# Patch mixer, output projection stage: completion semaphores of the Wout slab loads and the waits that consume them

A Trainium2 kernel in raw Bass, reviewed for correctness before it was run.

## The reference

~~~python
import numpy as np
import jax
import jax.numpy as jnp
def _softmax(x, axis=-1):
    return jax.nn.softmax(x, axis=axis)
def _gelu(x):
    return jax.nn.gelu(x, approximate=True)
def _silu(x):
    return jax.nn.silu(x)
def _sigmoid(x):
    return jax.nn.sigmoid(x)
def _layernorm(x, axis=-1, eps=1e-05):
    m = jnp.mean(x, axis=axis, keepdims=True)
    v = jnp.var(x, axis=axis, keepdims=True)
    return (x - m) / jnp.sqrt(v + eps)
def _scatter_add(tgt, idx, src, axis=0):
    return tgt.at[idx].add(src)
def _segment_sum(src, seg, n):
    return jax.ops.segment_sum(src, seg, n)
kernel_name = 'mk_conv_preact_d4_conv_nhwc16_r4_50ad56'
def setup_inputs(seed: int=0):
    np.random.seed(seed)
    _w = jnp.asarray
    def _rec_inputs():
        import jax
        import jax.numpy as jnp
        _gk = jax.random.key(seed)
        x = -0.0003929 + 0.9999 * jax.random.normal(jax.random.fold_in(_gk, 1), (4, 128, 128, 16), jnp.float32)
        return x
    x = _rec_inputs()
    def _L0_conv_setup():
        import jax, jax.numpy as jnp
        import numpy as np
        ORDER = 8
        IN_DIM = 16
        OUT_DIM = 16
        B, L1, L2 = (4, 128, 128)
        key = jax.random.key(seed)
        k1, k2, k3, k4 = jax.random.split(key, 4)
        scale = 1.0 / ORDER
        x = jax.random.normal(k1, (B, L1, L2, IN_DIM), dtype=jnp.float32)
        h0 = jax.random.normal(k2, (IN_DIM, OUT_DIM, 1, 1), dtype=jnp.float32) * scale
        numerators = jax.random.normal(k3, (4, IN_DIM, OUT_DIM, ORDER, ORDER), dtype=jnp.float32) * scale
        denumerator = jax.random.normal(k4, (IN_DIM, OUT_DIM, ORDER, ORDER), dtype=jnp.float32) * scale
        return {'x': x, 'h0': h0, 'numerators': numerators, 'denumerator': denumerator}
    _L0_conv_all = _L0_conv_setup()
    _L0_conv_in = {k: v for k, v in _L0_conv_all.items() if k in ('h0', 'numerators', 'denumerator')}
    del _L0_conv_all
    def _L1_conv_setup():
        import jax, jax.numpy as jnp
        import numpy as np
        P = 8
        DIM = 16
        HEADS = 4
        LN_EPS = 1e-06
        def _conv_patch(x, W, b):
            y = jax.lax.conv_general_dilated(x, W, window_strides=(P, P), padding='VALID', dimension_numbers=('NHWC', 'HWIO', 'NHWC'))
            return y + b
        def _proj_heads(x, W, b):
            y = _conv_patch(x, W, b)
            B, hh, ww, _ = y.shape
            y = y.reshape(B, hh, ww, DIM, P, P, HEADS)
            y = y.transpose(0, 6, 1, 4, 2, 5, 3)
            return y.reshape(B, HEADS, hh * P, ww * P, DIM)
        def _to_patch(t):
            B, hd, H, W, c = t.shape
            t = t.reshape(B, hd, H // P, P, W // P, P, c)
            return t.transpose(0, 1, 6, 2, 4, 3, 5)
        def _from_patch(t):
            B, hd, c, hh, ww, _, _ = t.shape
            t = t.transpose(0, 1, 3, 5, 4, 6, 2)
            return t.reshape(B, hd, hh * P, ww * P, c)
        key = jax.random.key(seed)
        ks = jax.random.split(key, 6)
        B, H, W, Cin = (4, 64, 64, 16)
        feat = DIM * HEADS * P * P
        s_qkv = 0.02
        inp = {'x': jax.random.normal(ks[0], (B, H, W, Cin), jnp.float32), 'Wq': jax.random.normal(ks[1], (P, P, Cin, feat), jnp.float32) * s_qkv, 'bq': jnp.zeros((feat,), jnp.float32), 'Wk': jax.random.normal(ks[2], (P, P, Cin, feat), jnp.float32) * s_qkv, 'bk': jnp.zeros((feat,), jnp.float32), 'Wv': jax.random.normal(ks[3], (P, P, Cin, feat), jnp.float32) * s_qkv, 'bv': jnp.zeros((feat,), jnp.float32), 'ln_scale': jnp.ones((DIM,), jnp.float32), 'ln_bias': jnp.zeros((DIM,), jnp.float32), 'Wout': jax.random.normal(ks[4], (P, P, HEADS * DIM, DIM * P * P), jnp.float32) * 0.02, 'bout': jnp.zeros((DIM * P * P,), jnp.float32)}
        return inp
    _L1_conv_all = _L1_conv_setup()
    _L1_conv_in = {k: v for k, v in _L1_conv_all.items() if k in ('Wq', 'bq', 'Wk', 'bk', 'Wv', 'bv', 'ln_scale', 'ln_bias', 'Wout', 'bout')}
    del _L1_conv_all
    def _L2_conv_setup():
        import jax, jax.numpy as jnp
        import numpy as np
        key = jax.random.key(seed)
        k1, k2, k3 = jax.random.split(key, 3)
        x = jax.random.normal(k1, (16, 128, 128, 16), dtype=jnp.float32)
        filters = jax.random.normal(k2, (3, 3, 16, 16), dtype=jnp.float32) * 0.05
        bias = jax.random.normal(k3, (16,), dtype=jnp.float32) * 0.05
        return {'x': x, 'filters': filters, 'bias': bias}
    _L2_conv_all = _L2_conv_setup()
    _L2_conv_in = {k: v for k, v in _L2_conv_all.items() if k in ('filters', 'bias')}
    del _L2_conv_all
    def _L3_conv_setup():
        import jax, jax.numpy as jnp
        import numpy as np
        ORDER = 8
        IN_DIM = 16
        OUT_DIM = 16
        B, L1, L2 = (4, 128, 128)
        key = jax.random.key(seed)
        k1, k2, k3, k4 = jax.random.split(key, 4)
        scale = 1.0 / ORDER
        x = jax.random.normal(k1, (B, L1, L2, IN_DIM), dtype=jnp.float32)
        h0 = jax.random.normal(k2, (IN_DIM, OUT_DIM, 1, 1), dtype=jnp.float32) * scale
        numerators = jax.random.normal(k3, (4, IN_DIM, OUT_DIM, ORDER, ORDER), dtype=jnp.float32) * scale
        denumerator = jax.random.normal(k4, (IN_DIM, OUT_DIM, ORDER, ORDER), dtype=jnp.float32) * scale
        return {'x': x, 'h0': h0, 'numerators': numerators, 'denumerator': denumerator}
    _L3_conv_all = _L3_conv_setup()
    _L3_conv_in = {k: v for k, v in _L3_conv_all.items() if k in ('h0', 'numerators', 'denumerator')}
    del _L3_conv_all
    return {'x': x, 'L0_conv_h0': _L0_conv_in['h0'], 'L0_conv_numerators': _L0_conv_in['numerators'], 'L0_conv_denumerator': _L0_conv_in['denumerator'], 'L1_conv_Wq': _L1_conv_in['Wq'], 'L1_conv_bq': _L1_conv_in['bq'], 'L1_conv_Wk': _L1_conv_in['Wk'], 'L1_conv_bk': _L1_conv_in['bk'], 'L1_conv_Wv': _L1_conv_in['Wv'], 'L1_conv_bv': _L1_conv_in['bv'], 'L1_conv_ln_scale': _L1_conv_in['ln_scale'], 'L1_conv_ln_bias': _L1_conv_in['ln_bias'], 'L1_conv_Wout': _L1_conv_in['Wout'], 'L1_conv_bout': _L1_conv_in['bout'], 'L2_conv_filters': _L2_conv_in['filters'], 'L2_conv_bias': _L2_conv_in['bias'], 'L3_conv_h0': _L3_conv_in['h0'], 'L3_conv_numerators': _L3_conv_in['numerators'], 'L3_conv_denumerator': _L3_conv_in['denumerator']}
def reference(x, L0_conv_h0, L0_conv_numerators, L0_conv_denumerator, L1_conv_Wq, L1_conv_bq, L1_conv_Wk, L1_conv_bk, L1_conv_Wv, L1_conv_bv, L1_conv_ln_scale, L1_conv_ln_bias, L1_conv_Wout, L1_conv_bout, L2_conv_filters, L2_conv_bias, L3_conv_h0, L3_conv_numerators, L3_conv_denumerator):
    import jax
    import jax.numpy as jnp
    def _L0_conv_ref(x, h0, numerators, denumerator):
        import jax, jax.numpy as jnp
        import numpy as np
        ORDER = 8
        IN_DIM = 16
        OUT_DIM = 16
        B, L1, L2 = (4, 128, 128)
        l1, l2 = (x.shape[-3], x.shape[-2])
        a = jnp.pad(denumerator, ((0, 0), (0, 0), (1, 0), (1, 0)), constant_values=1.0)
        b = jnp.pad(numerators, ((0, 0), (0, 0), (0, 0), (1, 0), (1, 0)), constant_values=0.0)
        H_truncated = jnp.fft.rfft2(b, s=(l1, l2)) / jnp.fft.rfft2(a, s=(l1, l2))
        h_truncated = jnp.fft.irfft2(H_truncated, s=(l1, l2))
        H = jnp.fft.rfft2(h_truncated, s=(2 * l1, 2 * l2))
        H_cc = H[0]
        H_full = h0 + H_cc
        X = jnp.fft.rfft2(x, s=(2 * l1, 2 * l2), axes=(-3, -2))
        Y = jnp.einsum('...hwi,ijhw->...hwj', X, H_full)
        y = jnp.fft.irfft2(Y, s=(2 * l1, 2 * l2), axes=(-3, -2))
        return y[..., :l1, :l2, :]
    def _L1_conv_ref(x, Wq, bq, Wk, bk, Wv, bv, ln_scale, ln_bias, Wout, bout):
        import jax, jax.numpy as jnp
        import numpy as np
        P = 8
        DIM = 16
        HEADS = 4
        LN_EPS = 1e-06
        def _conv_patch(x, W, b):
            y = jax.lax.conv_general_dilated(x, W, window_strides=(P, P), padding='VALID', dimension_numbers=('NHWC', 'HWIO', 'NHWC'))
            return y + b
        def _proj_heads(x, W, b):
            y = _conv_patch(x, W, b)
            B, hh, ww, _ = y.shape
            y = y.reshape(B, hh, ww, DIM, P, P, HEADS)
            y = y.transpose(0, 6, 1, 4, 2, 5, 3)
            return y.reshape(B, HEADS, hh * P, ww * P, DIM)
        def _to_patch(t):
            B, hd, H, W, c = t.shape
            t = t.reshape(B, hd, H // P, P, W // P, P, c)
            return t.transpose(0, 1, 6, 2, 4, 3, 5)
        def _from_patch(t):
            B, hd, c, hh, ww, _, _ = t.shape
            t = t.transpose(0, 1, 3, 5, 4, 6, 2)
            return t.reshape(B, hd, hh * P, ww * P, c)
        q = _proj_heads(x, Wq, bq)
        k = _proj_heads(x, Wk, bk)
        v = _proj_heads(x, Wv, bv)
        qf = jnp.fft.rfft2(_to_patch(q))
        kf = jnp.fft.rfft2(_to_patch(k))
        out = jnp.fft.irfft2(qf * kf, s=(P, P))
        out = _from_patch(out)
        mu = out.mean(-1, keepdims=True)
        var = ((out - mu) ** 2).mean(-1, keepdims=True)
        out = (out - mu) * jax.lax.rsqrt(var + LN_EPS) * ln_scale + ln_bias
        out = v * out
        B, hd, H, W, c = out.shape
        out = out.transpose(0, 2, 3, 1, 4).reshape(B, H, W, hd * c)
        y = _conv_patch(out, Wout, bout)
        Bo, hh, ww, _ = y.shape
        y = y.reshape(Bo, hh, ww, DIM, P, P).transpose(0, 1, 4, 2, 5, 3)
        return y.reshape(Bo, hh * P, ww * P, DIM)
    def _L2_conv_ref(x, filters, bias):
        import jax, jax.numpy as jnp
        import numpy as np
        out = jax.lax.conv_general_dilated(x, filters, window_strides=(1, 1), padding='SAME', dimension_numbers=('NHWC', 'HWIO', 'NHWC'))
        return out + bias
    def _L3_conv_ref(x, h0, numerators, denumerator):
        import jax, jax.numpy as jnp
        import numpy as np
        ORDER = 8
        IN_DIM = 16
        OUT_DIM = 16
        B, L1, L2 = (4, 128, 128)
        l1, l2 = (x.shape[-3], x.shape[-2])
        a = jnp.pad(denumerator, ((0, 0), (0, 0), (1, 0), (1, 0)), constant_values=1.0)
        b = jnp.pad(numerators, ((0, 0), (0, 0), (0, 0), (1, 0), (1, 0)), constant_values=0.0)
        H_truncated = jnp.fft.rfft2(b, s=(l1, l2)) / jnp.fft.rfft2(a, s=(l1, l2))
        h_truncated = jnp.fft.irfft2(H_truncated, s=(l1, l2))
        H = jnp.fft.rfft2(h_truncated, s=(2 * l1, 2 * l2))
        H_cc = H[0]
        H_full = h0 + H_cc
        X = jnp.fft.rfft2(x, s=(2 * l1, 2 * l2), axes=(-3, -2))
        Y = jnp.einsum('...hwi,ijhw->...hwj', X, H_full)
        y = jnp.fft.irfft2(Y, s=(2 * l1, 2 * l2), axes=(-3, -2))
        return y[..., :l1, :l2, :]
    def _gn(v, G=8, eps=1e-05):
        B_, H_, W_, C_ = v.shape
        g = v.reshape(B_, H_, W_, G, C_ // G)
        m = jnp.mean(g, axis=(1, 2, 4), keepdims=True)
        s = jnp.var(g, axis=(1, 2, 4), keepdims=True)
        return ((g - m) / jnp.sqrt(s + eps)).reshape(v.shape)
    def _ln_c(v, eps=1e-06):
        m = jnp.mean(v, axis=-1, keepdims=True)
        s = jnp.var(v, axis=-1, keepdims=True)
        return (v - m) / jnp.sqrt(s + eps)
    def _ln_t(v, eps=1e-05):
        m = jnp.mean(v, axis=-1, keepdims=True)
        s = jnp.var(v, axis=-1, keepdims=True)
        return (v - m) / jnp.sqrt(s + eps)
    def _to_tokens(v):
        B_, H_, W_, C_ = v.shape
        return v.reshape(B_, H_ * W_, C_)
    def _from_tokens(t, like):
        return t.reshape(like.shape)
    x = x + _L0_conv_ref(_gn(x), L0_conv_h0, L0_conv_numerators, L0_conv_denumerator)
    x = x + _L1_conv_ref(_gn(x), L1_conv_Wq, L1_conv_bq, L1_conv_Wk, L1_conv_bk, L1_conv_Wv, L1_conv_bv, L1_conv_ln_scale, L1_conv_ln_bias, L1_conv_Wout, L1_conv_bout)
    x = x + _L2_conv_ref(_gn(x), L2_conv_filters, L2_conv_bias)
    x = x + _L3_conv_ref(_gn(x), L3_conv_h0, L3_conv_numerators, L3_conv_denumerator)
    return x
_drawn_inputs = setup_inputs
def setup_inputs(seed=0):
    import zlib
    import numpy as np
    out = dict(_drawn_inputs(seed))
    spreads = {'L1_conv_bq': (0.0, 0.309),
     'L1_conv_bk': (0.0, 0.295),
     'L1_conv_bv': (0.0, 0.305),
     'L1_conv_ln_scale': (1.0, 0.6),
     'L1_conv_ln_bias': (0.0, 0.405),
     'L1_conv_bout': (0.0, 0.354)}
    factors = {'L2_conv_bias': 8.0}
    for name, (base, spread) in spreads.items():
        noise = np.random.default_rng([zlib.crc32(name.encode()), seed]).standard_normal(out[name].shape)
        drawn = base * np.exp(spread * noise) if base else spread * noise
        out[name] = jnp.asarray(drawn.astype(out[name].dtype))
    for name, factor in factors.items():
        out[name] = (out[name] * factor).astype(out[name].dtype)
    return out
~~~

## The kernel before

This version failed with a semaphore race:

~~~text
SemaphoreRace: Activation (I-23629) waits for semaphore $141 m_out_in >= 32, which can be met by SP (I-14784) (incremented it to 16), SP (I-14785) (incremented it to 32) and also by SP (I-14787) (incremented it to 48), SP (I-14788) (incremented it to 64): on hardware the wait may pass after either.
~~~

Parts that the change does not touch are left out, as marked.

~~~python
from contextlib import ExitStack
import numpy as np
import concourse.bass as bass
from concourse import mybir
ALU = mybir.AluOpType
ACT = mybir.ActivationFunctionType
AX = mybir.AxisListType
F32 = mybir.dt.float32
def allocators(nc, ctx, prefix):
    sems = []
    def clear():
        nc.clear_and_free_semaphores(sems)
        nc.all_engine_barrier()
    ctx.callback(clear)
    def sb(name, shape, dt=F32):
        return ctx.enter_context(nc.sbuf_tensor(prefix + name, shape, dt))
    def ps(name, shape):
        return ctx.enter_context(nc.psum_tensor(prefix + name, shape, F32))
    def sem(name):
        sems.append(nc.alloc_semaphore(name=prefix + name))
        return sems[-1]
    return sb, ps, sem
L, FW, B, C = 128, 64, 4, 16
LAGS = 4
HALF = L // 2
ROW = 2 * (HALF + LAGS)
def dft_tables():
# ... lines 28 to 30 left out
    p, q = np.repeat(np.arange(1, 9), 8), np.tile(np.arange(1, 9), 8)
# ... lines 32 to 75 left out
def patch_tables():
    f64 = np.float64
    u, v = np.repeat(np.arange(8), 8), np.tile(np.arange(8), 8)
# ... lines 79 to 98 left out
GROUPS = L // 4
# ... lines 100 to 107 left out
def build_filters(nc, io, scratch, const):
    QUARTERS, PAIRS = 8, 64
    NB, OCTETS, CHUNKS = 18, 9, 8
    CHUNK_AT = {4: 0, 5: 1, 6: 2, 7: 3, 12: 4, 13: 5, 14: 6, 17: 7}
    LAG_GROUPS = {1: range(0, 3), 2: range(3, 6), 3: range(6, 8), 9: range(8, 11), 10: range(11, 14), 11: range(14, 16)}
    SLOT_UNITS = {4: range(0, 3), 5: range(3, 6), 6: range(6, 9), 7: range(9, 12), 8: range(12, 16), 12: range(16, 19),
                  13: range(19, 22), 14: range(22, 25), 15: range(25, 28), 16: range(28, 30), 17: range(30, 32)}
    LAST = 3
    KB, PIECES = L // 8, 8
    with ExitStack() as ctx:
# ... lines 118 to 148 left out
        far_ready, far_out = sem("far_ready"), sem("far_out")
        stored = [sem(f"stored{k}") for k in range(2)]
        block = ctx.enter_context(nc.Block())
        def width(blk):
# ... lines 153 to 168 left out
        def _(sp):
# ... lines 170 to 182 left out
            def store(q, jp, piece):
# ... lines 184 to 186 left out
                sp.dma_start(scratch["filters"][at, :, q, jp].rearrange("g p n -> p g n"),
                             stage[:, jp, at].rearrange("p g m k s -> p g (m k s)")).then_inc(stored[jp], 16)
            def step(q):
                for blk in range(NB):
# ... lines 191 to 202 left out
            for jp in range(2):
                sp.wait_ge(stored[jp], 16 * PIECES * QUARTERS)
        def first_axis(q, c, bank):
            for m, b in enumerate(blocks_of(c)):
# ... lines 207 to 310 left out
        def _(act):
# ... lines 312 to 329 left out
            def slots_out(q, u):
                jp, kb = u // KB, u % KB
                act.wait_ge(far_ready, q * 2 * KB + u + 1)
                if kb == 0 and not (isinstance(q, int) and q == 0):
                    act.wait_ge(stored[jp], 16 * PIECES * q)
                nc.scalar.activation(stage[:, jp, :, :, kb, :], far(slot_bank(u)).rearrange("p g j (c s) -> p g (j c) s", c=2),
                                     ACT.Copy).then_inc(far_out, 1)
# ... lines 337 to 465 left out
def spectrum(nc, image, source, scratch, const, tag):
    with ExitStack() as ctx:
# ... lines 468 to 488 left out
        turn_ready, cols_ready, freq_ready, rows_ready = sem("turn_ready"), sem("cols_ready"), sem("freq_ready"), sem("rows_ready")
        stored = [sem(f"stored{k}") for k in range(4)]
        block = ctx.enter_context(nc.Block())
        @block.sync
        def _(sp):
# ... lines 494 to 499 left out
            for u in range(2 * C):
                i, par = u // 2, u % 2
                sp.wait_ge(rows_ready, u + 1)
                for part in range(2):
                    sp.dma_start(scratch["spectrum"][part, i, par * FW:(par + 1) * FW],
                                 rows[part * FW:(part + 1) * FW, u % 4].rearrange("p b q t -> p (b q t)")).then_inc(stored[u % 4], 16)
            for k in range(4):
                sp.wait_ge(stored[k], 16 * 2 * (2 * C // 4))
        @block.vector
        def _(dve):
# ... lines 510 to 541 left out
        def _(act):
# ... lines 543 to 545 left out
            for u in range(2 * C):
                act.wait_ge(freq_ready, u + 1)
                if u >= 4:
                    act.wait_ge(stored[u % 4], 32 * (u // 4))
                nc.scalar.activation(rows[:, u % 4, :, :, LAGS:], freq[u % 2][:].rearrange("p b (t q) -> p b q t", q=2), ACT.Copy).then_inc(rows_ready, 1)
        @block.tensor
# ... lines 552 to 579 left out
def convolve(nc, layer, spare, scratch, tag):
    KB, RING = HALF // LAGS, 4
    N_BATCHES = GROUPS // RING
    RUN = B * ROW - LAGS
    POINTS, HALVES_DONE = 12, 8
    SPREAD = (0, 1, 2, 4, 5, 6, 8, 9)
    EVEN, ODD, SUM = range(3)
    with ExitStack() as ctx:
# ... lines 588 to 599 left out
        progress, odd_out, both_ready, acc_out = (sem(n) for n in ("progress", "odd_out", "both_ready", "acc_out"))
        stored = [sem(f"stored{k}") for k in range(RING)]
        block = ctx.enter_context(nc.Block())
        def acc_of(k, phase):
# ... lines 604 to 683 left out
        def _(dve):
            def drain(n, k):
                dve.wait_ge(odd_out, RING * n + k + 1)
                nc.vector.tensor_tensor(both[:, k % 2], acc_of(k, EVEN), odd[:, k % 2, :, 1:], ALU.add).then_inc(both_ready, 1)
                dve.wait_ge(stored[k], 16 * (n + 1))
                nc.vector.tensor_tensor(out[:, k, :, :, 0], acc_of(k, EVEN), odd[:, k % 2, :, 0:HALF], ALU.add)
            def finish(n, k):
# ... lines 691 to 712 left out
        def _(act):
# ... lines 714 to 725 left out
            def store(n, k):
                act.wait_ge(acc_out, RING * n + k + 1)
                act.dma_start(scratch["products"][bass.ds(4 * (RING * n + k), 4)].rearrange("s j c n -> (s j c) n"),
                              out[:, k].rearrange("p b t q -> p (b t q)")).then_inc(stored[k], 16)
            for k in range(RING):
                act.sem_inc(stored[k], 16)
            for k in range(2):
                lower_half(0, k)
# ... lines 734 to 743 left out
            for k in range(RING):
                act.wait_ge(stored[k], 16 * (N_BATCHES + 1))
def back_to_image(nc, image, out_dram, scratch, const, tag):
    QUARTERS = 4
    UNITS = [(quarter, b) for quarter in range(QUARTERS) for b in range(B)]
# ... lines 749 to 790 left out
PATCHES = 1024
N = 512
# ... lines 793 to 799 left out
def to_patches(nc, io, image, mean, rstd, raw, x, w, scratch, const, tag):
    with ExitStack() as ctx:
# ... lines 802 to 805 left out
        turn = [ps(f"turn{k}", [128, 4, L]) for k in range(4)]
        ident_in, average_in, turned, moved, stored = (sem(n) for n in ("ident_in", "average_in", "turned", "moved", "stored"))
        xs = sb("xs", [128, 8, N])
        next_in = [sem(f"next_in{k}") for k in range(2)]
# ... lines 810 to 814 left out
        def _(sp):
# ... lines 816 to 819 left out
            for half in range(2):
                sp.wait_ge(moved, 8 * half + 8)
                sp.dma_start(scratch["patches"][half], xt[:, :, N * half:N * half + N]).then_inc(stored, 16)
            sp.wait_ge(stored, 32)
        @block.tensor
        def _(pe):
# ... lines 826 to 848 left out
            act.wait_ge(step, 6)
            nc.scalar.activation(std[:], var[:], ACT.Sqrt, bias=eps[:, 0:1]).then_inc(std_ready, 1)
            for b in range(2):
                act.wait_ge(scaled, b + 1)
                split_high(nc.scalar, x[:, 0, :, 256 * b:256 * b + 256], xs[:, :, 256 * b:256 * b + 256]).then_inc(x_high, 1)
        @block.gpsimd
        def _(pool):
            for k in range(2):
                pool.wait_ge(w_high, k + 1)
                split_low(nc.gpsimd, w[k][:, 1], heads_of(raw[:, k], 0), w[k][:, 0]).then_inc(w_low, 1)
        @block.vector
        def _(dve):
            dve.memset(eps[:], 1e-5).then_inc(step, 1)
            for b in range(B):
                dve.wait_ge(moved, 4 * b + 4)
                for r in range(8):
                    nc.vector.bn_stats(stats[:, b, r], xt[:, r, 256 * b:256 * b + 256]).then_inc(stats_ready, 1)
            dve.wait_ge(sum_ready, 1)
            nc.vector.tensor_reduce(mean[:], tot[:], AX.X, ALU.add).then_inc(step, 1)
            dve.wait_ge(step, 2)
            nc.vector.tensor_tensor(dev[:], sample[:, :, :, 1], mean[:].unsqueeze(2).broadcast_to([128, B, 16]),
                                    ALU.subtract).then_inc(step, 1)
            dve.wait_ge(step, 3)
            nc.vector.tensor_tensor(dev[:], dev[:], dev[:], ALU.mult).then_inc(step, 1)
            dve.wait_ge(step, 4)
            nc.vector.scalar_tensor_tensor(out=spread[:], in0=sample[:, :, :, 2], scalar=1.0 / 128, in1=dev[:],
                                           op0=ALU.mult, op1=ALU.add).then_inc(step, 1)
            dve.wait_ge(sum_ready, 2)
            nc.vector.tensor_reduce(var[:], tot[:], AX.X, ALU.add).then_inc(step, 1)
            dve.wait_ge(std_ready, 1)
            nc.vector.reciprocal(rstd[:], std[:]).then_inc(step, 1)
            dve.wait_ge(step, 7)
            for b in range(2):
                at = slice(256 * b, 256 * b + 256)
                nc.vector.tensor_scalar(xs[:, :, at], xt[:, :, at], mean[:, b:b + 1], rstd[:, b:b + 1],
                                        ALU.subtract, ALU.mult).then_inc(scaled, 1)
            for b in range(2):
                at = slice(256 * b, 256 * b + 256)
                dve.wait_ge(x_high, b + 1)
                split_low(nc.vector, x[:, 1, :, at], xs[:, :, at], x[:, 0, :, at]).then_inc(x_low, 1)
def patch_mixer(nc, io, x, w, mean, rstd, raw, scratch, const, tag):
    STEPS, SPLITS, SLABS, SPILLED, RING = 16, 24, 12, 8, 3
    BANK_OF_ROW, LAST_ROWS = (3, 4, 5, 6, 7, 2, 0, 1), (6, 7, 5, 0, 1, 2, 3, 4)
    USE_ORDER = [8, 9, 10, 11] + [v for n in range(8) for v in (n, 12 + n)] + list(range(20, 32))
    USED_AT = {v: n for n, v in enumerate(USE_ORDER)}
    Q, K = 0, 1
    with ExitStack() as ctx:
        sb, ps, sem = allocators(nc, ctx, tag)
        store = sb("store", [128, 4, 8, N])
        with nc.sbuf_tensor(tag + "sums", [128, 4, N], F32) as sums:
            pass
        u_out = sb("u_out", [128, 2, 2, N], R32)
        bias = [sb(f"bias_{n}", [128, 8, 4]) for n in "qkv"]
        scale_shift = sb("scale_shift", [128, 8, 2])
        bout = sb("bout", [128, 8])
        eps = sb("eps", [128, 1])
        to_freq = [sb(f"to_freq_{n}", [128, 2, 2, 128], R32) for n in "qk"]
        gather = sb("gather", [128, 64])
        over_dims = sb("over_dims", [128, 128])
        whole = sb("whole", [128, N])
        with nc.sbuf_tensor(tag + "spill", [128, SPILLED, N], F32) as spill:
            pass
        src = [sb(f"src_{n}", [128, 2, 2, N], R32) for n in "qk"]
        qf = sb("qf", [128, 2, 2, N])
        pf = sb("pf", [128, 2, 2, N])
        bank = [ps(f"bank{k}", [128, N]) for k in range(8)]
        square = qf
        raw_out = [qf[:, k].rearrange("p d n -> p (d n)") for k in range(2)]
        inverse = pf[:].rearrange("p k d n -> p (k d) n")
        w_out = [src[k][:].rearrange("p k m n -> p (k m n)").rearrange("p (m r s c) -> p m r s c", m=2, r=8, c=C) for k in range(2)]
        rest_of_x = store[:, 0]
        xs = raw[:, 1]
        to_freq_raw = [qf[:, 0, n, 0:256] for n in range(2)]
        acc_q, acc_k, freq, bank_back = bank[0:2], bank[2], (bank[3:5], bank[5:7]), bank[7]
        moments = bank[3:7]
        transforms_in, consts_in, vec_in, bias_in, bout_in, over_dims_in = (sem(n) for n in (
            "transforms_in", "consts_in", "vec_in", "bias_in", "bout_in", "over_dims_in"))
        consts_high, consts_low, eps_set = sem("consts_high"), sem("consts_low"), sem("eps_set")
        raw_in, high, low = ([sem(f"{n}_{m}") for m in range(2)] for n in ("raw_in", "high", "low"))
        done, out = ([sem(f"{n}_{m}") for m in "qk"] for n in ("done", "out"))
        src_high, src_low, qf_done, qf_out, kf_done, pf_ready, o_done, o_out = (sem(n) for n in (
            "src_high", "src_low", "qf_done", "qf_out", "kf_done", "pf_ready", "o_done", "o_out"))
        added_up, mean_done, centred, squared, paired, squares_added, var_done, std_ready, inverted = (sem(n) for n in (
            "added_up", "mean_done", "centred", "squared", "paired", "squares_added", "var_done", "std_ready", "inverted"))
        v_done, spilled, normed_ready, affine_ready, used = (sem(n) for n in ("v_done", "spilled", "normed_ready", "affine_ready", "used"))
        out_in, out_high, out_low, tile_done, acc_done, summed, stored, rest_in = (sem(n) for n in (
            "out_in", "out_high", "out_low", "tile_done", "acc_done", "summed", "stored", "rest_in"))
        xs_in, scaled, x_high, x_low = sem("xs_in"), sem("scaled"), sem("x_high"), sem("x_low")
        block = ctx.enter_context(nc.Block())
        @block.sync
        def _(sp):
            w_dram = io["Wout"].rearrange("a b (h d e) n -> h d e (a b) n", h=4, e=2)
            def load_query_or_key(b, half, d):
                if half == 0 and d == 1:
                    sp.wait_ge(low[b], 1)
                elif d:
                    sp.wait_ge(low[b], SPLITS * half + 2 * d - 1)
                sp.dma_start(raw[:, b], slabs(io[("Wq", "Wk")[b]])[d]).then_inc(raw_in[b], 16)
            def load_value(half, d):
                if d < 2:
                    sp.wait_ge(low[d], SPLITS * half + STEPS - 1)
                else:
                    for g in range(2):
                        sp.wait_ge(low[g], SPLITS * half + STEPS + d - 2)
                sp.dma_start(raw[:, d % 2], slabs(io["Wv"])[d]).then_inc(raw_in[d % 2], 16)
            def load_out(half, j):
                if j < 2:
                    sp.wait_ge(squares_added, 16 * (half + 1))
                else:
                    sp.wait_ge(out_low, 32 * half + j - 1)
                for e in range(2):
                    sp.dma_start(raw_out[j % 2][64 * e:64 * e + 64], w_dram[j % 4, j // 4, e]).then_inc(out_in, 16)
            for n, name in enumerate(("patch_q", "patch_k")):
                sp.dma_start(to_freq_raw[n], const[name]).then_inc(transforms_in, 16)
            for n, name in enumerate(("bq", "bk", "bv")):
                for e in range(2):
                    sp.dma_start(bias[n][64 * e:64 * e + 64], io[name].rearrange("(d a p h) -> a p d h", d=8, a=2, h=4)[e]
                                 ).then_inc(bias_in, 16)
            sp.dma_start(gather[:], const["patch_back"]).then_inc(consts_in, 16)
            sp.dma_start(over_dims[:], const["over_dims"]).then_inc(over_dims_in, 16)
            with nc.allow_non_contiguous_dma(reason="16 values and the bias, once"):
                for e in range(2):
                    for k, name in enumerate(("ln_scale", "ln_bias")):
                        sp.dma_start(scale_shift[64 * e:64 * e + 64, :, k],
                                     io[name].rearrange("(o d a) -> a o d", o=1, a=2)[e].broadcast_to([64, 8])).then_inc(vec_in, 16)
                for s in range(8):
                    sp.dma_start(bout[C * s:C * s + C], io["bout"].rearrange("(c r s) -> s c r", r=8, s=8)[s]).then_inc(bout_in, 16)
            for half in range(2):
                for d in range(1, 8):
                    for b in range(2):
                        load_query_or_key(b, half, d)
                for d in range(8):
                    load_value(half, d)
                load_out(half, 0)
                load_out(half, 1)
                if half == 0:
                    for g in range(2):
                        sp.wait_ge(low[g], STEPS + 6)
                    load_query_or_key(Q, 1, 0)
                    for g in range(2):
                        sp.wait_ge(low[g], STEPS + 7)
                    sp.dma_start(xs, scratch["patches"][1]).then_inc(xs_in, 16)
                for j in range(2, 32):
                    load_out(half, j)
                    if half == 0 and j == 16:
                        sp.wait_ge(x_low, 2)
                        load_query_or_key(K, 1, 0)
                    if j == 31:
                        sp.wait_ge(out_low, 32 * half + 29)
                        sp.dma_start(rest_of_x, scratch["patches"][half]).then_inc(rest_in, 16)
                for n, r in enumerate(LAST_ROWS):
                    sp.wait_ge(summed, 8 * half + n + 1)
                    sp.dma_start(scratch["patches"][half][:, r], rest_of_x[:, r]).then_inc(stored, 16)
            sp.wait_ge(stored, 16 * 16)
        @block.tensor
        def _(pe):
            def project(T, n, k):
                half, t = divmod(T, STEPS)
                if T == STEPS:
                    pe.wait_ge(summed, 3 if n == K else k + 1)
                    pe.wait_ge(x_low, 2)
                elif n == Q and T:
                    pe.wait_ge(out[Q], 2 * T + k - 1)
                elif n == K and 2 * T + k:
                    pe.wait_ge(out[K], 2 * T + k)
                if k == 0 and T:
                    pe.wait_ge(low[n], SPLITS * half + t)
                acc = acc_q[k] if n == Q else acc_k
                for r in range(8):
                    mm = split_product(pe, acc[:], [w[n][:, m, r, k] for m in range(2)], [x[:, m, r] for m in range(2)],
                                       r == 0, r == 7)
                mm.then_inc(done[n], 1)
            def transform(T, n, k):
                pe.wait_ge(src_low, 4 * T + 2 * n + k + 1)
                if T == STEPS and k == 0:
                    pe.wait_ge(summed, 7 if n else 5)
                if 2 * T + k:
                    pe.wait_ge(pf_ready if n else qf_out, 2 * T + k)
                for p, (a, b) in enumerate(((0, 0), (0, 1), (1, 0))):
                    for d in range(2):
                        dim = slice(64 * d, 64 * d + 64)
                        mm = pe.matmul(freq[n][d][:], to_freq[n][dim, a, d], src[n][dim, k, b], start=p == 0, stop=p == 2)
                mm.then_inc(kf_done if n else qf_done, 1)
            def back(T, k):
                pe.wait_ge(pf_ready, 2 * T + k + 1)
                if T == STEPS and k == 0:
                    pe.wait_ge(summed, 8)
                if 2 * T + k:
                    pe.wait_ge(o_out, 2 * T + k)
                for d in range(2):
                    mm = pe.matmul(bank_back[64 * d:64 * d + 64], gather[:], pf[:, k, d], start=True, stop=True)
                mm.then_inc(o_done, 1)
            def step(T):
                first = T % STEPS == 0
                project(T, Q, 0)
                project(T, Q, 1)
                if T == 0:
# ... lines 1046 to 1082 left out
            def output(half, j):
                k = j % 2
                pe.wait_ge(out_low, 32 * half + j + 1)
                for r in (range(8) if j < 31 else LAST_ROWS):
                    if j == 0:
# ... lines 1088 to 1095 left out
                    if j == 31:
                        mm.then_inc(acc_done, 1)
                if j < 31:
                    mm.then_inc(tile_done, 1)
            for half in range(2):
                T = STEPS * half + STEPS - 1
                for t in range(STEPS):
                    step(STEPS * half + t)
                average(half, 0)
                average(half, 1)
                value(half, 0)
                transform(T, K, 1)
                back(T, 0)
                value(half, 1)
                back(T, 1)
                value(half, 2)
                average(half, 2)
                average(half, 3)
                value(half, 3)
                variance(half, 0)
                value(half, 4)
                variance(half, 1)
                value(half, 5)
                value(half, 6)
                value(half, 7)
                variance(half, 2)
                value(half, 8)
                value(half, 9)
                variance(half, 3)
                for v in range(10, 32):
                    value(half, v)
                for j in range(32):
                    output(half, j)
        @block.scalar
        def _(act):
            def split(b, half, t):
                i = SPLITS * half + t
                act.wait_ge(raw_in[b], 16 * (SLABS * half + t // 2))
                if t:
                    act.wait_ge(done[b], 2 * (STEPS * half + t))
                else:
                    act.wait_ge(v_done, 32 * half)
                split_high(nc.scalar, w[b][:, 0], heads_of(raw[:, b], t % 2)).then_inc(high[b], 1)
            def split_value(half, s):
                d, g = s // 2, s % 2
                act.wait_ge(raw_in[d % 2], 16 * (SLABS * half + 8 + d // 2))
                if s < 2:
                    act.wait_ge(done[g], 2 * STEPS * (half + 1))
                else:
                    act.wait_ge(v_done, 32 * half + 2 * s - 2)
                split_high(nc.scalar, w[g][:, 0], heads_of(raw[:, d % 2], g)).then_inc(high[g], 1)
            def evacuate(T, n, k):
                d, at = T % STEPS // 2, 2 * (T % 2) + k
                act.wait_ge(done[n], 2 * T + k + 1)
                if T:
                    act.wait_ge(kf_done if n else qf_done, 2 * T + k - 1)
                acc = acc_q[k] if n == Q else acc_k
                nc.scalar.activation(src[n][:, k, 0], acc[:], ACT.Identity, bias=bias[n][:, d, at:at + 1]).then_inc(src_high, 1)
                if 4 * T + 2 * n + k:
                    act.wait_ge(src_low, 4 * T + 2 * n + k)
                nc.scalar.activation(whole[:], acc[:], ACT.Identity, bias=bias[n][:, d, at:at + 1]).then_inc(out[n], 1)
            def spectrum_out(T, k):
                act.wait_ge(qf_done, 2 * T + k + 1)
                if T:
                    act.wait_ge(pf_ready, 2 * T + k - 1)
                for d in range(2):
                    op = nc.scalar.activation(qf[:, k, d], freq[Q][d][:], ACT.Copy)
                op.then_inc(qf_out, 1)
            def take_square(half, head, i):
                n = 16 * half + 4 * head + i
                act.wait_ge(centred, n + 1)
                if head == 0 and i < 2:
                    act.wait_ge(pf_ready, 2 * STEPS * (half + 1))
                else:
                    act.wait_ge(squares_added, n - 1)
                nc.scalar.activation(square[:, n % 2], store[:, head, 2 * i:2 * i + 2], ACT.Square).then_inc(squared, 1)
            def root(half, head):
                act.wait_ge(var_done, 4 * half + head + 1)
                if head == 0:
                    act.wait_ge(o_done, 2 * STEPS * (half + 1))
                nc.scalar.activation(inverse[:, head], moments[head][:], ACT.Sqrt, bias=eps[:, 0:1]).then_inc(std_ready, 1)
            def spill_out(half, v):
                d, head = v // 4, v % 4
                act.wait_ge(v_done, 32 * half + v + 1)
                act.wait_ge(kf_done if v >= 4 else qf_done, 2 * STEPS * (half + 1))
                nc.scalar.activation(spill[:, v], bank[v % RING][:], ACT.Identity, bias=bias[2][:, d, head:head + 1]).then_inc(spilled, 1)
            def shift(half, n):
                v = USE_ORDER[n]
                at = store[:, v % 4, v // 4]
                act.wait_ge(normed_ready, 32 * half + n + 1)
                nc.scalar.activation(at, at, ACT.Identity, scale=scale_shift[:, v // 4, 0:1], bias=scale_shift[:, v // 4, 1:2]
                                     ).then_inc(affine_ready, 1)
            def split_out(half, j):
                act.wait_ge(out_in, 32 * (32 * half + j + 1))
                act.wait_ge(used, 32 * half + USED_AT[j] + 1)
                if j < 2:
                    act.wait_ge(used, 32 * half + USED_AT[SPILLED - 1] + 1)
                    act.wait_ge(var_done, 4 * half + 4)
                else:
                    act.wait_ge(tile_done, 31 * half + j - 1)
                split_high(nc.scalar, w_out[j % 2][:, 0], raw_out[j % 2].rearrange("p (c r s) -> p r s c", r=8, s=8))
                split_high(nc.scalar, u_out[:, j % 2, 0], store[:, j % 4, j // 4]).then_inc(out_high, 1)
            act.wait_ge(transforms_in, 32)
            for n in range(2):
                split_high(nc.scalar, to_freq[n][:, 0].rearrange("p d f -> p (d f)"), to_freq_raw[n]).then_inc(consts_high, 1)
            act.wait_ge(bias_in, 96)
            act.wait_ge(consts_low, 2)
            act.wait_ge(eps_set, 1)
            act.wait_ge(vec_in, 64)
            for half in range(2):
                for t in range(STEPS):
                    T = STEPS * half + t
                    evacuate(T, Q, 0)
                    evacuate(T, Q, 1)
                    spectrum_out(T, 0)
                    if t + 1 < STEPS:
                        split(Q, half, t + 1)
                    else:
                        split_value(half, 0)
                    evacuate(T, K, 0)
                    evacuate(T, K, 1)
                    spectrum_out(T, 1)
                    if t + 1 < STEPS:
                        split(K, half, t + 1)
                    else:
                        split_value(half, 1)
                spill_out(half, 0)
                take_square(half, 0, 0)
                take_square(half, 0, 1)
                spill_out(half, 1)
                split_value(half, 2)
                take_square(half, 0, 2)
                take_square(half, 0, 3)
                spill_out(half, 2)
                take_square(half, 1, 0)
                take_square(half, 1, 1)
                spill_out(half, 3)
                take_square(half, 1, 2)
                take_square(half, 1, 3)
                split_value(half, 3)
                root(half, 0)
                take_square(half, 2, 0)
                take_square(half, 2, 1)
                spill_out(half, 4)
                root(half, 1)
                take_square(half, 2, 2)
                take_square(half, 2, 3)
                spill_out(half, 5)
                split_value(half, 4)
                take_square(half, 3, 0)
                take_square(half, 3, 1)
                spill_out(half, 6)
                take_square(half, 3, 2)
                take_square(half, 3, 3)
                spill_out(half, 7)
                split_value(half, 5)
                root(half, 2)
                shift(half, 0)
                shift(half, 1)
                root(half, 3)
                for n in range(2, 32):
                    v = USE_ORDER[n]
                    if n == 2:
                        split_value(half, 6)
                    shift(half, n)
                    if v % 2 and 11 <= v < 2 * STEPS - 3:
                        split_value(half, (v + 3) // 2)
                    if n == 28 or n == 29:
                        split_out(half, n - 28)
                for j in range(2, 32):
                    split_out(half, j)
                    if half == 0 and j == 10:
                        act.wait_ge(v_done, 32)
                        for b in range(2):
                            act.wait_ge(scaled, b + 1)
                            split_high(nc.scalar, x[:, 0, :, 256 * b:256 * b + 256], xs[:, :, 256 * b:256 * b + 256]).then_inc(x_high, 1)
                    if half == 0 and (j == 18 or j == 25):
                        split(j // 25, 1, 0)
        @block.vector
        def _(dve):
# ... lines 1276 to 1288 left out
            def pixels_out(T, k):
                dve.wait_ge(o_done, 2 * T + k + 1)
                if T == STEPS and k == 0:
                    dve.wait_ge(stored, 16 * 8)
                nc.vector.tensor_copy(store[:, 2 * (T % 2) + k, T % STEPS // 2], bank_back[:]).then_inc(o_out, 1)
            def centre(half, head):
# ... lines 1295 to 1332 left out
            def split_out(half, j):
                dve.wait_ge(out_high, 32 * half + j + 1)
                split_low(nc.vector, w_out[j % 2][:, 1], raw_out[j % 2].rearrange("p (c r s) -> p r s c", r=8, s=8), w_out[j % 2][:, 0])
                split_low(nc.vector, u_out[:, j % 2, 1], store[:, j % 4, j // 4], u_out[:, j % 2, 0]).then_inc(out_low, 1)
            dve.memset(eps[:], 1e-6).then_inc(eps_set, 1)
            for n in range(2):
# ... lines 1339 to 1341 left out
            for half in range(2):
                T = STEPS * half + STEPS - 1
# ... lines 1344 to 1400 left out
                if half == 0:
                    dve.wait_ge(bout_in, 16 * 8)
                dve.wait_ge(rest_in, 16 * (half + 1))
                for n, r in enumerate(LAST_ROWS):
                    dve.wait_ge(acc_done, 8 * half + n + 1)
                    nc.vector.scalar_tensor_tensor(out=rest_of_x[:, r], in0=bank[BANK_OF_ROW[r]][:], scalar=bout[:, r:r + 1],
                                                   in1=rest_of_x[:, r], op0=ALU.add, op1=ALU.add).then_inc(summed, 1)
        @block.gpsimd
        def _(pool):
# ... lines 1410 to 1413 left out
            def add(T, k):
# ... lines 1415 to 1420 left out
                if d == 1:
                    if half:
                        pool.wait_ge(acc_done, 8)
                    nc.gpsimd.tensor_tensor(sums[:, head], store[:, head, 0], store[:, head, 1], ALU.add).then_inc(added_up, 1)
                else:
# ... lines 1426 to 1436 left out
            for half in range(2):
                for t in range(STEPS):
                    T = STEPS * half + t
# ... lines 1440 to 1455 left out
def local_conv(nc, io, image, scratch, const, tag):
    with ExitStack() as ctx:
# ... lines 1458 to 1471 left out
        edge_in = [sem(f"edge_in{b}") for b in range(B)]
        acc_done, res_ready, turned, moved = sem("acc_done"), sem("res_ready"), sem("turned"), sem("moved")
        xt_in = [sem(f"xt_in{b}") for b in range(B)]
        average_in, stats_ready, step, sum_ready = sem("average_in"), sem("stats_ready"), sem("step"), sem("sum_ready")
# ... lines 1476 to 1522 left out
        def _(pe):
# ... lines 1524 to 1538 left out
            for t in range(16):
# ... lines 1540 to 1546 left out
                if w4 == 0:
                    pe.wait_ge(edge_in[b], 16 * 6)
                nc.tensor.matmul(acc[t % 3][:], cross[:], edge[:, b, 4 * w4:4 * w4 + 4], start=False, stop=True).then_inc(acc_done, 1)
                if t >= 1:
                    turn_tile(t - 1)
            turn_tile(15)
        @block.vector
        def _(dve):
# ... lines 1555 to 1579 left out
            for t in range(16):
                dve.wait_ge(acc_done, t + 1)
                if t >= 3:
                    dve.wait_ge(turned, t - 2)
# ... lines 1584 to 1587 left out
def build(nc, io, const, out):
    scratch = {
        "filters": nc.dram_tensor("filters_dram", (GROUPS, 128, 8, 2, 256), F32, kind="Internal").ap(),
        "spectrum": nc.dram_tensor("spectrum_dram", (2, C, L, B * ROW), F32, kind="Internal").ap(),
        "products": nc.dram_tensor("products_dram", (L, C, 2, B * L), F32, kind="Internal").ap(),
        "patches": nc.dram_tensor("patches_dram", (2, 128, 8, N), F32, kind="Internal").ap(),
    }
    build_filters(nc, io, scratch, const)
    with nc.sbuf_tensor("mean1", [128, B], F32) as mean, nc.sbuf_tensor("rstd1", [128, B], F32) as rstd:
        with nc.sbuf_tensor("raw_weights", [128, 2, 8, 512], F32) as raw:
            with nc.sbuf_tensor("image0", [128, B, L, C], F32) as image:
# ... lines 1599 to 1601 left out
            with nc.sbuf_tensor("xn", [128, 2, 8, N], R32) as x:
                with nc.sbuf_tensor("w0", [128, 2, 8, 2, 128], R32) as w0, nc.sbuf_tensor("w1", [128, 2, 8, 2, 128], R32) as w1:
                    to_patches(nc, io, image, mean, rstd, raw, x, (w0, w1), scratch, const, "tp_")
                    patch_mixer(nc, io, x, (w0, w1), mean, rstd, raw, scratch, const, "m_")
    with nc.sbuf_tensor("image1", [128, B, L, C], F32) as image:
        local_conv(nc, io, image, scratch, const, "l_")
        spectrum(nc, image, None, scratch, const, "s3_")
        with nc.sbuf_tensor("spare", [128, 2, 8, 512], F32) as spare:
            convolve(nc, 1, spare, scratch, "c3_")
        back_to_image(nc, image, out, scratch, const, "b3_")
INPUTS = {
# ... lines 1613 to 1618 left out
def kernel(**inputs):
# ... lines 1620 to 1625 left out
    for name, short in INPUTS.items():
        a = _np.ascontiguousarray(inputs[name])
        arrays[f"in_{name}"] = a
        io[short] = nc.dram_tensor(f"in_{name}", a.shape, _mybir.dt.from_np(a.dtype), kind="ExternalInput").ap()
    for layer in range(2):
        io[f"num{layer}"] = io[f"num{layer}"][0]
    for name, table in {**dft_tables(), **patch_tables()}.items():
        a = _np.ascontiguousarray(table.astype(_np.float32))
        arrays[f"const_{name}"] = a
        const[name] = nc.dram_tensor(f"const_{name}", a.shape, _mybir.dt.float32, kind="ExternalInput").ap()
    out = nc.dram_tensor("out_dram", (4, 128, 128, 16), _mybir.dt.float32, kind="ExternalOutput").ap()
# ... lines 1637 to 1640 left out
~~~

## The change

The output projection streams 32 slabs of `Wout` per half through two staging buffers, `raw_out[0]` and `raw_out[1]`. Slabs 0 and 1 are loaded back to back, so one shared counter cannot tell which slab has landed. The change gives each staging buffer its own semaphore, `out_in[j % 2]`. The Activation wait becomes a per-buffer count, so each wait can only be met by the two DMAs that fill that buffer.

~~~diff
--- before.py
+++ after.py
@@ -930,10 +930,11 @@
             "src_high", "src_low", "qf_done", "qf_out", "kf_done", "pf_ready", "o_done", "o_out"))
         added_up, mean_done, centred, squared, paired, squares_added, var_done, std_ready, inverted = (sem(n) for n in (
             "added_up", "mean_done", "centred", "squared", "paired", "squares_added", "var_done", "std_ready", "inverted"))
         v_done, spilled, normed_ready, affine_ready, used = (sem(n) for n in ("v_done", "spilled", "normed_ready", "affine_ready", "used"))
-        out_in, out_high, out_low, tile_done, acc_done, summed, stored, rest_in = (sem(n) for n in (
-            "out_in", "out_high", "out_low", "tile_done", "acc_done", "summed", "stored", "rest_in"))
+        out_in = [sem(f"out_in{k}") for k in range(2)]
+        out_high, out_low, tile_done, acc_done, summed, stored, rest_in = (sem(n) for n in (
+            "out_high", "out_low", "tile_done", "acc_done", "summed", "stored", "rest_in"))
         xs_in, scaled, x_high, x_low = sem("xs_in"), sem("scaled"), sem("x_high"), sem("x_low")
         block = ctx.enter_context(nc.Block())
         @block.sync
         def _(sp):
@@ -956,9 +957,9 @@
                     sp.wait_ge(squares_added, 16 * (half + 1))
                 else:
                     sp.wait_ge(out_low, 32 * half + j - 1)
                 for e in range(2):
-                    sp.dma_start(raw_out[j % 2][64 * e:64 * e + 64], w_dram[j % 4, j // 4, e]).then_inc(out_in, 16)
+                    sp.dma_start(raw_out[j % 2][64 * e:64 * e + 64], w_dram[j % 4, j // 4, e]).then_inc(out_in[j % 2], 16)
             for n, name in enumerate(("patch_q", "patch_k")):
                 sp.dma_start(to_freq_raw[n], const[name]).then_inc(transforms_in, 16)
             for n, name in enumerate(("bq", "bk", "bv")):
                 for e in range(2):
@@ -1185,9 +1186,9 @@
                 act.wait_ge(normed_ready, 32 * half + n + 1)
                 nc.scalar.activation(at, at, ACT.Identity, scale=scale_shift[:, v // 4, 0:1], bias=scale_shift[:, v // 4, 1:2]
                                      ).then_inc(affine_ready, 1)
             def split_out(half, j):
-                act.wait_ge(out_in, 32 * (32 * half + j + 1))
+                act.wait_ge(out_in[j % 2], 32 * (16 * half + j // 2 + 1))
                 act.wait_ge(used, 32 * half + USED_AT[j] + 1)
                 if j < 2:
                     act.wait_ge(used, 32 * half + USED_AT[SPILLED - 1] + 1)
                     act.wait_ge(var_done, 4 * half + 4)
~~~

## The check

The check is the build for the chip, then a run in the instruction-level simulator with its race detector on. The run must end, and the outputs must be finite and agree with the reference within bounds. The ways it can end:

A. it passes
B. a data race: two accesses to the same memory (SBUF, PSUM or DRAM) that nothing orders, a PSUM bank conflict among them
C. a semaphore race: a wait that different increments can meet, or an increment or clear that is not ordered with a wait and can change what the wait sees
D. deadlock or hang: instructions wait on each other for ever, whether the build finds the cycle, the simulator stops, or the run times out
E. NaN or inf turns up in an output or on the way
F. wrong values: finite, but they differ from the reference by more than the check allows
G. a read of memory that was never written or still holds another tile's data, or an access out of bounds
H. the build refuses the kernel: no space, an operand or instruction that the hardware rules do not allow, or a check of the builder such as low-precision accumulation
I. the chip stops the program with an error

## The review, before the run

**The changed semaphore.** Each `load_out` issues two DMAs of 16, so slab j adds 32 to `out_in[j % 2]`.
- Each half has 16 slabs per parity. The wait `32 * (16 * half + j // 2 + 1)` runs 32..512 in half 0 and 544..1024 in half 1, so the counts match.
- Slab j is issued after `out_low >= 32 * half + j - 1`. That means the Vector engine finished slab j-2, after Activation had passed its wait on the same semaphore. Only one slab per semaphore is in flight.
- Between halves, slabs 0 and 1 follow `summed`, which needs `acc_done`, which needs `out_low` 32. Safe.
- One extra semaphore near $141 stays under 256.

**Other DMA semaphores here.**
- `transforms_in` 32, `bias_in` 96, `vec_in` 64 and `bout_in` 128 are each waited at their full total.
- `raw_in[b]` counts 12 in half 0 (7 query/key, 4 value, 1 prefetched). Each reload follows `low`, so one load is in flight.
- `stored` at 128 is met only by all eight half-0 stores, because half-1 stores depend on later `summed` counts.

**Buffers of the output stage.**
- `raw_out` aliases `qf`. The first loads wait for `squares_added`, 16 per half.
- `w_out` aliases `src`, and by allocation `spill`. `USED_AT[7]` is 18, so the wait for `used` 19 covers every spilled slab.
- `u_out` aliases `sums`. `var_done` and `tile_done` (31 per half) guard it, and Pool waits for `acc_done` 8 in half 1.
- `rest_of_x` is `store[:, 0]`. Its last reader is j = 28, covered by `out_low` 29.
- `xs` lies in `raw[:, 1]`. It is loaded after `low` 23 on both, and the buffer is reused after `x_low` 2.
- Shapes agree: `w_dram[...]` gives [64, 1024], and `raw_out` holds 16·8·8 = 1024.

**Bank hand-over between halves.** `LAST_ROWS` maps to banks 0..7 in order.
- `project` Q waits for `summed` k+1 for bank k.
- `transform` waits for 5 and 7, and `back` for 8. These two keep their ordinary waits beside the special one.

**The least trusted place: `project` at T = 16.** `acc_k` is one bank, `bank[2]`, used for both k = 0 and k = 1. Ordinarily `elif n == K and 2 * T + k` waits for `out[K] >= 2T + k`, so K1 starts only after Activation has evacuated K0.
- At T = 16 the branch `if T == STEPS` replaces that wait with `pe.wait_ge(summed, 3 if n == K else k + 1)` and `x_low` 2.
- Both are already satisfied when K0 starts. Nothing visible makes K1 wait for `out[K]` 33.
- K1's first matmul restarts bank 2, which `evacuate(16, K, 0)` reads twice, for `src` and then for `whole`.
- Activation reaches that evacuation only after `spectrum_out(16, 0)` and a weight split, so the Tensor engine can be well ahead.
- The Trainium skill's PSUM page says the hardware does not arbitrate a Tensor write against another engine's access to the same bank and quadrant. It raises a collision, and colliding reads mostly return wrong data.

The hidden remainder of `step` could close this if `transform(T, K, 0)` ran before `project(T, K, 1)`. Its `src_low` 67 would imply that K0 was evacuated. The visible schedule suggests otherwise. Activation evacuates K0 and K1 before `spectrum_out(T, 1)`, and the tail defers `transform(T, K, 1)` and both `back` calls past the next projections. That fits K1 being issued before K0's transform. At T = 16 there is probably no deferred work from an earlier step in between either.

The earlier run stopped at a half-0 output wait, so it gives no evidence that this second-half path has run. `local_conv` and the second spectrum pass are in the same position, although the visible `edge_in[b]` and per-slot `stored` counts are consistent.

**Numerics.** The change does not touch arithmetic.

Chances: A 0.33, B 0.38, C 0.11, D 0.06, E 0.01, F 0.06, G 0.03, H 0.01, I 0.01.

Forecast: B.

## The result

The version failed with a data race.

~~~text
PsumBankConflict: PSUM bank conflict (core 0): Activation READ(m_bank2) and the earlier PE WRITE(m_bank2) both use PSUM bank 2, partitions 0-31, and nothing orders them: the earlier instruction is PE instruction #14317 and engine Activation is only synchronized with PE instructions through #14314. Two engines may not access one 2048-byte PSUM bank within the same 32-partition quadrant at the same time, reads included and whether or not their bytes overlap (here partitions 0-127 on PE and 0-127 on Activation): the bank is one single-ported RAM per partition and the hardware does not arbitrate. On trn2 the NEFF runs to completion and NRT reports TRAINIUM_NC_ERROR_TYPE_PSUM_COLLISION (NRT_EXEC_COMPLETED_WITH_ERR, code 1004), a colliding read can return corrupted data and a colliding Activation or DVE write is mostly dropped; measured for every pairing of a PE write, an Activation read or write and a DVE read or write in one block, clean across quadrants and across banks. Order the two with a semaphore wait, or put them on different banks. (neuron-cc's scheduler fences such pairs, in a pass concourse does not run; Tile serializes the accesses to each PSUM bank.)
Prior Instruction I-19073 :  PE Matmult out=[dt.float32@m_bank2_set:[[512, 128], [1, 512]]] in=[dt.float32r@xn_set:[[8192, 128], [1, 512]], dt.float32r@w1_set+2176:[[4096, 128], [1, 128]]] start_tensor_calc=False stop_tensor_calc=False tile_size=(128, 128) tile_position=(0, 0) 
Current Instruction I-23825 : ACT Activation wait:S[m_kf_done]>=31 out=[dt.float32r@m_src_k_set:[[2048, 128], [1, 512]]] in=[dt.float32@m_bank2_set:[[512, 128], [1, 512]], dt.float32@m_bias_k_set:[[32, 128], [1, 1]], 1, 0] func=ActivationFunctionType.Identity  update:S[m_src_high]++1
~~~

## The repair

A later version passed the same check. Against the failing version:

~~~diff
--- before.py
+++ after.py
@@ -999,19 +999,19 @@
                         sp.dma_start(rest_of_x, scratch["patches"][half]).then_inc(rest_in, 16)
                 for n, r in enumerate(LAST_ROWS):
                     sp.wait_ge(summed, 8 * half + n + 1)
                     sp.dma_start(scratch["patches"][half][:, r], rest_of_x[:, r]).then_inc(stored, 16)
             sp.wait_ge(stored, 16 * 16)
         @block.tensor
         def _(pe):
             def project(T, n, k):
                 half, t = divmod(T, STEPS)
-                if T == STEPS:
+                if T == STEPS and (n == Q or k == 0):
                     pe.wait_ge(summed, 3 if n == K else k + 1)
                     pe.wait_ge(x_low, 2)
                 elif n == Q and T:
                     pe.wait_ge(out[Q], 2 * T + k - 1)
                 elif n == K and 2 * T + k:
                     pe.wait_ge(out[K], 2 * T + k)
                 if k == 0 and T:
                     pe.wait_ge(low[n], SPLITS * half + t)
                 acc = acc_q[k] if n == Q else acc_k
~~~

## Why

**The fault.** `project` writes K results into a single bank: `acc = acc_q[k] if n == Q else acc_k`, with `acc_k` being `bank[2]`. Both k = 0 and k = 1 of every trip use it. The wait that keeps k = 1 off the bank until Activation has emptied it is this one:

`elif n == K and 2 * T + k: pe.wait_ge(out[K], 2 * T + k)`

At T = 16 the branch `if T == STEPS:` is taken first, so the `elif` is never reached. The replacement wait is `pe.wait_ge(summed, 3 if n == K else k + 1)` with `x_low` 2. For K it asks for `summed` 3 whether k is 0 or 1. K0 has already passed both waits, so they hold nothing back for K1. The special branch covers the hand-over from half 0 to half 1, and it drops the hand-over from K0 to K1 inside the trip.

**Decoding the message.**
- The Activation instruction waits for `kf_done` >= 31. In `evacuate` that wait is `2 * T + k - 1`, so 2T + k = 32. It is the first read in `evacuate(16, K, 0)`, and its output is at the start of `src_k`, as k = 0 gives.
- The Tensor instruction reads weights at `w1_set+2176`. In the `[128, 2, 8, 2, 128]` layout the offset of `[:, m, r, k]` is 2048m + 256r + 128k, and 2176 is m = 1, r = 0, k = 1. Its `start_tensor_calc` is False. So it is an early matmul of a K1 projection, still at r = 0.
- Activation is synchronised with the Tensor engine only through #14314. That is consistent with the `done[K]` 33 which the last matmul of K0 raises. The conflicting write is #14317, three instructions later.

Nothing therefore stopped K1 from restarting bank 2 while Activation was still due to read K0 from it, once for `src` and once for `whole`.

**The failing change and this fault.** The `out_in` edit does not touch these lines. The run before it stopped at Activation I-23629 and this one stopped at Activation I-23825, so the earlier stop hid the conflict. The `project` text is the same in both versions.

**The repair.** The condition becomes `if T == STEPS and (n == Q or k == 0):`.
- K1 at T = 16 now falls through to `pe.wait_ge(out[K], 2 * T + k)`, which is `out[K]` >= 33. Half 0 gives 32 increments (16 trips, two each). The 33rd comes from the second and last read in `evacuate(16, K, 0)`, so the bank is free when the wait passes.
- K1 loses its `summed` 3 and `x_low` 2 waits. K0 has already made both on the same engine, earlier in program order.
- K0 keeps the special branch. The third entry of `LAST_ROWS` is row 5, whose bank is 2, so `summed` 3 means the Vector engine has read bank 2.
- Q keeps it too. Q uses separate banks 0 and 1, and `summed` k + 1 covers each of them.

This is a cure and not a silencing: a real ordering edge is added between the read and the write. It is the only hunk, and the version with it passed. That pass also covers the `out_in` waits in both halves.

**What is not settled.** The body of `split_product` and part of `step` are left out, so the reading of #14314 as the last matmul of K0 rests on the counts above. No run shows which values a collision would have produced.

## On a chip

Yes, it would do harm: the Trainium skill's PSUM page states that a Tensor write and a ScalarE read of one bank and quadrant at the same time are not arbitrated, raise a collision error (status 1004) and mostly give the reader wrong data. Even without a same-cycle collision, the code lets K1's partial sums replace K0's result before Activation reads it, and that follows from the missing order which the message reports, whatever the bank rule.

## The review in hindsight

The review named the fault and the letter. The deciding step was comparing the special branch with the wait it displaces: "At T = 16 the branch `if T == STEPS` replaces that wait", followed by "Both are already satisfied when K0 starts." That step asked which hazards the ordinary wait covered, and found that `summed` covers the previous half's reader but not this trip's.

The bank sharing came from `acc_k` being one bank, against two in `acc_q`. The remaining doubt, whether `transform(T, K, 0)` might precede K1, lay in lines left out of `step`. The review argued from the visible Activation order that it does not, and the message agrees.

The reasoning that the earlier run had stopped in half 0, and so said nothing of the second half, also held. The review's counts for `out_in` are borne out by the repaired version, which keeps them and passes.

## What to carry to other kernels

When a special first-trip branch replaces a wait in an `if`/`elif` chain, list every hazard the displaced wait covered and check that the new one covers each. Do this for every call that takes the branch. A buffer used twice within one trip needs its own hand-over, even when its neighbours have one bank per use. A run that stopped early says nothing of later paths, so clearing one race can bring out an older one in untouched lines.
